# A change to a kernel

A Trainium2 kernel in Tile for eight cores. Each change is traced through the code before it is run; then its result is given, and at the end why.

## The inputs

From the reference program:

~~~python
kernel_name = 'mk_seq_postln_d2_jaxref_r4_4c2688'
~~~

The reference program's inputs, by name, type and shape, before any split over the cores:

~~~text
L0_attn_x: bfloat16 [2, 1024, 512]
L0_attn_Wk: bfloat16 [512, 512]
L0_attn_Wv: bfloat16 [512, 512]
L0_attn_Wr: bfloat16 [512, 512]
L0_attn_Wo: bfloat16 [512, 512]
L0_attn_time_decay: bfloat16 [16, 32]
L0_attn_time_first: bfloat16 [16, 32]
L0_ffn_SU_ug: bfloat16 [512]
L0_ffn_SU_dp: bfloat16 [2048]
L0_ffn_Wscale_ug: bfloat16 [4096]
L0_ffn_Wscale_dp: bfloat16 [512]
L0_ffn_W_up: bfloat16 [2048, 512]
L0_ffn_W_gate: bfloat16 [2048, 512]
L0_ffn_W_down: bfloat16 [512, 2048]
L1_attn_qkv_w: bfloat16 [1536, 512]
L1_attn_qkv_b: bfloat16 [1536]
L1_attn_out_w: bfloat16 [512, 512]
L1_attn_out_b: bfloat16 [512]
L1_ffn_router_w: bfloat16 [8, 512]
L1_ffn_shared_gate: bfloat16 [352, 512]
L1_ffn_shared_up: bfloat16 [352, 512]
L1_ffn_shared_down: bfloat16 [512, 352]
L1_ffn_w_gate: bfloat16 [8, 352, 512]
L1_ffn_w_up: bfloat16 [8, 352, 512]
L1_ffn_w_down: bfloat16 [8, 512, 352]
~~~

## The kernel

This version passes the check below. Parts that the changes do not touch are left out, as marked.

~~~python
import math
import ml_dtypes
import numpy as np
import concourse.bass as bass
from concourse import mybir
ALL = ("core_a", "core_b", "hbm")
GRP = [list(range(8))]
F32 = mybir.dt.float32
BF = mybir.dt.bfloat16
ACT = mybir.ActivationFunctionType
ALU = mybir.AluOpType
AX = mybir.AxisListType
BFNP = ml_dtypes.bfloat16
# ... lines 14 to 47 left out
def kernel(tc, ins, outs):
# ... lines 49 to 61 left out
    c_sel = nc.inline_tensor(sel.reshape(9, 3168).astype(BFNP), name="c_sel")
# ... lines 63 to 65 left out
    ):
        def T(shape, dt=BF, name=None):
            return sb.tile(shape, dt, name=name)
        cursor = {}
        def O_(region, shape, dt=BF, name=None, at=None):
            size = int(np.prod(shape[1:])) * (4 if dt == F32 else 2)
            size = (size + 31) // 32 * 32
            base = REGION[region] + (cursor.get(region, 0) if at is None else at)
            if at is None:
                cursor[region] = cursor.get(region, 0) + size
            return ov_pool.tile(shape, dt, name=name, offset=base)
        chain = []
        def bcast(dst, src, pattern, form):
            with tc.collective(replica_groups=GRP, shared_outs=[dst], sems=1, stream=len(chain)) as cc:
                (recv,) = cc.sems
                inc = cc.remote_dma_broadcast_einops(dst, src, remote_sem=recv, **{form: pattern})
                cc.wait_inc(recv, inc, acquire=[dst])
# ... lines 83 to 91 left out
        ld = nc.sync.dma_start
        idle = T([128, 512], BF, "idle")
        nc.vector.memset(idle[:], 0.0)
        tdff = T([128, 4], F32, "tdff")
# ... lines 96 to 98 left out
        ld(out=consts[:], in_=c_const[:, :])
        ident = consts[:, 0:128]
        had = consts[:, 128:384].rearrange("p (a b) -> p a b", a=2)
        tri_t = consts[:, 384:512]
        wkvr = O_("early", [128, 3, 512], BF, "wkvr")
        ld(out=wkvr[:, 0, :], in_=ins["L0_attn_Wk"][:, :])
        x_at = cursor["early"]
        x = O_("early", [128, 8, 512], BF, "x")
        xv = ins["L0_attn_x"][0].rearrange("(n p) h -> p n h", p=128)
        for n in range(2):
            ld(out=x[:, 2 * n : 2 * n + 2, :], in_=xv[:, 2 * n : 2 * n + 2, :])
        tdf = T([128, 2], BF, "tdf")
        ld(out=tdf[:, 0:1], in_=ins["L0_attn_time_decay"].rearrange("h (s o) -> (h s) o", o=1))
        ld(out=tdf[:, 1:2], in_=ins["L0_attn_time_first"].rearrange("h (s o) -> (h s) o", o=1))
        ld(out=wkvr[:, 1, :], in_=ins["L0_attn_Wv"][:, :])
        ld(out=wkvr[:, 2, :], in_=ins["L0_attn_Wr"][:, :])
        for n in range(2, 4):
            ld(out=x[:, 2 * n : 2 * n + 2, :], in_=xv[:, 2 * n : 2 * n + 2, :])
        wo_r = O_("early", [64, 512], BF, "wo_r")
        ld(out=wo_r[:], in_=ins["L0_attn_Wo"][:, :])
        gu_r = O_("early", [128, 2, 2, 512], BF, "gu_r")
        for g, k in enumerate(("L0_ffn_W_gate", "L0_ffn_W_up")):
            ld(out=gu_r[:, g, :, :], in_=ins[k].rearrange("(a p) h -> p a h", p=128))
        wd_r = O_("early", [64, 2048], BF, "wd_r")
        ld(out=wd_r[:], in_=ins["L0_ffn_W_down"][:, :])
        moe_r = O_("ffn", [88, 2, 4, 512], BF, "moe_r", at=48 * 1024)
        moe_h = O_("ext", [44, 2, 512], BF, "moe_h")
        for g, (wk, sk) in enumerate((("L1_ffn_w_gate", "L1_ffn_shared_gate"), ("L1_ffn_w_up", "L1_ffn_shared_up"))):
            ld(out=moe_r[:, g, :, :], in_=ins[wk][0].rearrange("(a p) h -> p a h", p=88))
            ld(out=moe_h[:, g, :], in_=ins[sk][:, :])
        qkv_r = O_("ext", [64, 3, 512], BF, "qkv_r")
        ld(
            out=qkv_r[:],
            in_=ins["L1_attn_qkv_w"].rearrange("(a p) h -> p a h", p=512)[bass.ds(pid * 64, 64), :, :],
        )
        md_r = O_("ext", [64, 8, 396], BF, "md_r")
        ld(out=md_r[:, :, 0:352], in_=ins["L1_ffn_w_down"].rearrange("e h i -> h e i"))
        ld(out=md_r[:, :, 352:396], in_=ins["L1_ffn_shared_down"].rearrange("h (e i) -> h e i", e=8))
        vecs = T([52, 128], BF, "vecs")
        ld(out=vecs[48:52, :], in_=ins["L0_ffn_SU_ug"].rearrange("(n p) -> n p", p=128))
        ld(out=vecs[0:32, :], in_=ins["L0_ffn_Wscale_ug"].rearrange("(n p) -> n p", p=128))
        ld(out=vecs[32:48, :], in_=ins["L0_ffn_SU_dp"].rearrange("(n p) -> n p", p=128))
        wsdp = T([64, 1], BF, "wsdp")
        ld(out=wsdp[:], in_=ins["L0_ffn_Wscale_dp"].rearrange("(n o) -> n o", o=1))
        ow_r = O_("ext", [64, 512], BF, "ow_r")
        ld(out=ow_r[:], in_=ins["L1_attn_out_w"][:, :])
        rt_r = T([8, 512], BF, "rt_r")
        ld(out=rt_r[:], in_=ins["L1_ffn_router_w"][:, :])
        xres = O_("early", [128, 2, 512], BF, "xres")
        ld(
            out=xres[:], in_=ins["L0_attn_x"][0, bass.ds((pid % 4) * 256, 256), :].rearrange("(t p) h -> p t h", p=128)
# ... lines 150 to 163 stand in the diff
        eps5 = T([128, 1], F32, "eps5")
        nc.gpsimd.memset(eps5[:], 1e-5)
        eps6 = T([128, 1], F32, "eps6")
        nc.gpsimd.memset(eps6[:], 1e-6)
        with tc.manual_schedule(engines=ORDERED), tc.psum_pool(name="psA", bufs=1) as psA:
            def bank(dt=F32, name="bk"):
                if dt == F32:
                    return psA.tile([128, 512], F32, name=name, tag="bk", bufs=8)
                return psA.tile([128, 1024], BF, name=name, tag="bk", bufs=8)
            def V_(out, in_):
                nc.vector.tensor_copy(out, in_)
            def A_(out, in_):
                nc.scalar.copy(out, in_)
            def keep_busy(dst, n):
                for _ in range(n):
                    nc.tensor.matmul(dst, idle[:, 0:128], idle[:], start=True, stop=True)
            keep_busy(bank(F32, "warm")[:], 7)
            wT = O_("early", [128, 3, 4, 128], BF, "wT")
            xT = O_("early", [128, 4, 1024], BF, "xT")
            rw = O_("early", [128, 2, 4, 256], BF, "rw")
            wt_s = O_("early", [128, 1024], F32, "wt_s")
            wv_s = O_("early", [128, 1024], F32, "wv_s")
            den = O_("early", [128, 1024], F32, "den")
            num = O_("early", [128, 1024], F32, "num")
            th = O_("early", [128, 1024], BF, "th")
            gu_s = O_("early", [128, 2, 2, 4, 128], BF, "gu_s")
            def prep_w(n, cp):
                pt = bank(BF, "ptw")
                for k in range(4):
                    nc.tensor.transpose(pt[:, k * 128 : (k + 1) * 128], wkvr[:, n, k * 128 : (k + 1) * 128], ident)
                cp(wT[:, n].rearrange("p k o -> p (k o)"), pt[:, 0:512])
            def prep_x(n0, cp):
                pt = bank(BF, "ptx")
                for j in range(2):
                    for k in range(4):
                        nc.tensor.transpose(
                            pt[:, (k * 2 + j) * 128 : (k * 2 + j + 1) * 128],
                            x[:, n0 + j, k * 128 : (k + 1) * 128],
                            ident,
# ... lines 203 to 208 left out
            def proj(half, n):
                sl = slice(half * 512, half * 512 + 512)
                pk = bank(F32, f"p{n}")
                for k in range(4):
                    nc.tensor.matmul(pk[:], wT[:, n, k, :], xT[:, k, sl], start=(k == 0), stop=(k == 3))
                if n == 0:
                    nc.scalar.activation(wt_s[:, sl], pk[:], ACT.Exp)
                if n == 2:
# ... lines 217 to 244 stand in the diff
            prep_x(0, V_)
            nc.scalar.activation(tdff[:, 2:3], tdf[:, 0:1], ACT.Exp)
            nc.scalar.activation(tdff[:, 0:1], tdff[:, 2:3], ACT.Exp, scale=-1.0)
            nc.scalar.activation(tdff[:, 1:2], tdf[:, 1:2], ACT.Exp)
            prep_x(2, A_)
            prep_w(1, V_)
            prep_w(2, V_)
            prep_x(4, V_)
            prep_x(6, A_)
            proj(0, 0)
            pv0 = proj(0, 1)
            proj(0, 2)
            mix(0, pv0)
            h4 = _hadamard(4)
            def gu_t(k, cp):
                pt = bank(BF, "ptgu")
                for g in range(2):
                    for hf in range(2):
                        c0 = (g * 2 + hf) * 128
                        nc.tensor.transpose(pt[:, c0 : c0 + 128], gu_r[:, g, hf, k * 128 : (k + 1) * 128], ident)
                cp(
                    gu_s[:, :, :, k, :].rearrange("p h g i -> p g h i"),
                    pt[:, 0:512].rearrange("p (g h i) -> p g h i", g=2, h=2),
                )
            proj(1, 0)
            wo_s = O_("early", [128, 4, 64], BF, "wo_s")
            pt = bank(BF, "ptwo")
            for k in range(4):
                nc.tensor.transpose(pt[:, k * 64 : (k + 1) * 64], wo_r[:, k * 128 : (k + 1) * 128], ident[0:64, 0:64])
# ... lines 274 to 297 stand in the diff
            GU = [O_("ffn", [128, 8, 1024], BF, f"GU{hf}") for hf in range(2)]
            for hf in range(2):
                bcast(GU[hf][:], gu_s[:, hf].rearrange("p g k i -> p (g k i)"), "R p f -> S p R f", "repeat")
            ptv = bank(BF, "ptv")
            nc.tensor.transpose(ptv[:, 0:52], vecs[0:52, :], ident[0:52, 0:52])
            vT = T([128, 52], F32, "vT")
            su_ug = T([128, 4], F32, "su_ug")
            rtT = T([128, 4, 8], BF, "rtT")
            for k in range(4):
                nc.tensor.transpose(ptv[:, 64 + k * 8 : 72 + k * 8], rt_r[:, k * 128 : (k + 1) * 128], ident[0:8, 0:8])
            ptwd = bank(BF, "ptwd")
            for j in range(16):
                nc.tensor.transpose(ptwd[:, j * 64 : (j + 1) * 64], wd_r[:, j * 128 : (j + 1) * 128], ident[0:64, 0:64])
            ptq = bank(BF, "ptq")
            for k in range(4):
                for a in range(3):
                    c0 = k * 192 + a * 64
                    nc.tensor.transpose(ptq[:, c0 : c0 + 64], qkv_r[:, a, k * 128 : (k + 1) * 128], ident[0:64, 0:64])
                c0 = 768 + k * 64
                nc.tensor.transpose(ptq[:, c0 : c0 + 64], ow_r[:, k * 128 : (k + 1) * 128], ident[0:64, 0:64])
            ptm = {}
            for g in range(2):
                for kk in range(2):
                    pt = bank(BF, "ptm")
                    for k2 in range(2):
                        ks = slice((kk * 2 + k2) * 128, (kk * 2 + k2 + 1) * 128)
                        for a in range(4):
                            c0 = k2 * 400 + a * 88
                            nc.tensor.transpose(pt[:, c0 : c0 + 88], moe_r[:, g, a, ks], ident[0:88, 0:88])
                        c0 = k2 * 400 + 352
                        nc.tensor.transpose(pt[:, c0 : c0 + 44], moe_h[:, g, ks], ident[0:44, 0:44])
# ... lines 329 to 331 left out
            for part in range(2):
                pt = bank(BF, "ptmd")
                for j in range(16 if part == 0 else 9):
                    b = part * 16 + j
                    w = min(128, 3168 - b * 128)
                    nc.tensor.transpose(pt[0:w, j * 64 : (j + 1) * 64], mdf[:, b * 128 : b * 128 + w], ident[0:64, 0:64])
                ptmd.append(pt)
            A_(vT[:], ptv[:, 0:52])
            A_(su_ug[:], ptv[:, 48:52])
# ... lines 341 to 346 stand in the diff
            A_(wsB[:], pb[:, 0:64])
            qkv_s = T([128, 4, 192], BF, "qkv_s")
            ow_s = T([128, 4, 64], BF, "ow_s")
            A_(qkv_s[:].rearrange("p k i -> p (k i)"), ptq[:, 0:768])
            A_(ow_s[:].rearrange("p k o -> p (k o)"), ptq[:, 768:1024])
            mg_s = [T([128, 4, 396], BF, f"mg_s{g}") for g in range(2)]
            for g in range(2):
                for kk in range(2):
                    (A_, V_)[kk](
                        mg_s[g][:, 2 * kk : 2 * kk + 2, :],
# ... lines 357 to 395 stand in the diff
            def sm(dt=F32, name="sm"):
                if dt == F32:
                    return ps.tile([128, 512], F32, name=name, tag="sm", bufs=2)
                return ps.tile([128, 1024], BF, name=name, tag="sm", bufs=2)
            def accum(t, name):
                return ps.tile([128, 512], F32, name=name, tag=f"acc{t}", bufs=1)
# ... lines 402 to 407 left out
            def rstd_dve(mv):
                v, y0, a, y1 = mv[:, 4:5], mv[:, 5:6], mv[:, 6:7], mv[:, 7:8]
                nc.vector.tensor_scalar(v, mv[:, 1:2], 1e-5, 256.0, ALU.add, ALU.mult)
                nc.vector.tensor_scalar(
                    y0.bitcast(mybir.dt.int32), v.bitcast(mybir.dt.int32), -0.5, float(0x5F3759DF), ALU.mult, ALU.add
                )
                nc.vector.scalar_tensor_tensor(a, y0, v, y0, ALU.mult, ALU.mult)
                nc.vector.scalar_tensor_tensor(y1, a, 3.0, y0, ALU.subtract, ALU.mult)
                nc.vector.scalar_tensor_tensor(a, y1, v, y1, ALU.mult, ALU.mult)
                nc.vector.scalar_tensor_tensor(mv[:, 2:3], a, 12.0, y1, ALU.subtract, ALU.mult)
            def rstd_act(mv):
                nc.scalar.activation(mv[:, 4:5], mv[:, 1:2], ACT.Ln, bias=eps5[:])
                nc.scalar.activation(mv[:, 2:3], mv[:, 4:5], ACT.Exp, scale=-0.5)
            def ln_apply(mv, pre, dst_bf):
                nc.vector.tensor_scalar(dst_bf, pre, mv[:, 0:1], mv[:, 2:3], ALU.subtract, ALU.mult)
            def ln_f32(mv, pre, dst_f32):
                nc.vector.scalar_tensor_tensor(mv[:, 3:4], mv[:, 0:1], -1.0, mv[:, 2:3], ALU.mult, ALU.mult)
                nc.scalar.activation(dst_f32, pre, ACT.Identity, bias=mv[:, 3:4], scale=mv[:, 2:3])
            def xb_tile(name):
                return sb.tile([128, 512], BF, name=name, tag="xb", bufs=2)
            def transpose_tokens(src, name):
                dst = sb.tile([128, 4, 128], BF, name=name + "T", tag="xTt", bufs=4)
                pt = sm(BF, "pt" + name)
                for k in range(4):
                    nc.tensor.transpose(pt[:, k * 128 : (k + 1) * 128], src[:, k * 128 : (k + 1) * 128], ident)
                nc.vector.tensor_copy(dst[:].rearrange("p k j -> p (k j)"), pt[:, 0:512])
                return dst
            pre = [T([128, 512], F32, f"pre{t}") for t in range(2)]
            x1 = [T([128, 512], F32, f"x1_{t}") for t in range(2)]
            x2 = [T([128, 512], F32, f"x2_{t}") for t in range(2)]
# ... lines 438 to 440 left out
            def wo_mm(t):
                po = sm(F32, "po")
                nc.tensor.matmul(po[:], ident, xres[:, t, :], start=True, stop=False)
# ... lines 444 to 449 left out
            QKV = T([128, 4, 8, 192], BF, "QKV")
            OW = T([128, 8, 256], BF, "OW")
# ... lines 452 to 454 left out
            def ffn_up(t, j):
                if j == 0:
                    acc[t] = accum(t, f"acc{t}")
                pgu = big("pgu")
                sil = [sb.tile([128, 128], BF, name="sil", tag="sil", bufs=12) for m in range(4)]
                hT[t][j] = O_("ffn", [128, 4, 128], BF, f"hT{t}{j}", at=48 * 1024 + (t * 4 + j) * 1024)
# ... lines 461 to 472 left out
                for m in range(4):
                    hf, R = order[4 * j + m]
                    ia = 2 * R + hf
                    nc.scalar.activation(
                        sil[m][:], pgu[:, 0, m * 128 : (m + 1) * 128], ACT.Silu, scale=vT[:, 16 + ia : 17 + ia]
                    )
                for m in range(4):
                    hf, R = order[4 * j + m]
                    ia = 2 * R + hf
                    nc.vector.scalar_tensor_tensor(
                        hT[t][j][:, m, :],
                        pgu[:, 1, m * 128 : (m + 1) * 128],
                        wsu[:, ia : ia + 1],
                        sil[m][:],
                        ALU.mult,
                        ALU.mult,
# ... lines 489 to 493 left out
            def ffn_ln(t):
                nc.vector.tensor_tensor(pre[t][:], acc[t][:], x1[t][:], ALU.add)
                x2b = xb_tile("x2b")
                mv = ln_stats(pre[t][:])
                (rstd_dve, rstd_act)[t](mv)
                ln_apply(mv, pre[t][:], x2b[:])
# ... lines 500 to 528 stand in the diff
                signed = sb.tile([128, 4, 128], BF, name="x1sT", tag="xTt", bufs=4)
                pt = ps.tile([128, 1024], BF, name="ptx1", tag="acc0", bufs=1)
                for k in range(4):
                    nc.tensor.transpose(pt[:, k * 128 : (k + 1) * 128], src[:, k * 128 : (k + 1) * 128], ident)
                for k in range(4):
                    nc.vector.tensor_scalar(
                        signed[:, k, :], pt[:, k * 128 : (k + 1) * 128], su_ug[:, k : k + 1], None, ALU.mult
                    )
                return signed
            def had_mm(signed):
                ph = ps.tile([128, 512], F32, name="ph", tag="acc1", bufs=1)
                for a in range(4):
                    for a2 in range(4):
                        s = 0 if h4[a, a2] > 0 else 1
                        nc.tensor.matmul(
                            ph[:, a * 128 : (a + 1) * 128], had[:, s, :], signed[:, a2, :], start=(a2 == 0), stop=(a2 == 3)
                        )
                dst = sb.tile([128, 4, 128], BF, name="x1T", tag="xTt", bufs=4)
                nc.scalar.activation(
# ... lines 548 to 566 stand in the diff
            WD = O_("ffn", [128, 8, 1024], BF, "WD")
            bcast(WD[:], wd_s[:].rearrange("p a o -> p (a o)"), "R p f -> S p R f", "repeat")
            WDv = WD[:].rearrange("p r (a o) -> p a r o", a=16)
            bcast(QKV[:], qkv_s[:], "R p k i -> S p k R i", "repeat")
            bcast(OW[:], ow_s[:].rearrange("p k o -> p (k o)"), "R p f -> S p R f", "repeat")
            ffn_up(0, 1)
            MG = [O_("moe", [128, 4, 8, 396], BF, f"MG{g}") for g in range(2)]
            bcast(MG[0][:], mg_s[0][:], "R p k i -> S p k R i", "repeat")
# ... lines 575 to 578 left out
                ffn_down(0, j)
            x2b, mv0 = ffn_ln(0)
            ffn_up(1, 1)
            ffn_down(1, 0)
            x2T0 = transpose_tokens(x2b, "x2")
# ... lines 584 to 589 stand in the diff
            bcast(MG[1][:], mg_s[1][:], "R p k i -> S p k R i", "repeat")
            kT = [O_("late", [64, 8, 128], BF, f"kT{t}", at=t * 2048) for t in range(2)]
            def k_rows(t):
                for b in range(2):
                    nc.vector.tensor_copy(kT[t][:, b * 4 : b * 4 + 4, :], QKM[t][64:128, b * 4 : b * 4 + 4, 0:128])
            sc = 1.0 / math.sqrt(32.0)
# ... lines 596 to 600 left out
            for t in range(2):
                for n, bk in enumerate(BANKS[t]):
                    c = 0
                    for j, s0 in bk:
                        for s in range(s0, 4):
                            where[t][(j, s)] = (n, c)
                            c += 128
# ... lines 608 to 614 stand in the diff
                for j, s0 in BANKS[t][n]:
                    w = (4 - s0) * 128
                    for h in range(2):
                        hp = slice(h * 32, h * 32 + 32)
                        nc.tensor.matmul(
                            pss[:, h, c : c + w],
                            kT[j % 2][hp, b * 4 + j // 2, :],
                            QKM[t][hp, b * 4 + s0 : b * 4 + 4, 0:128],
                            start=True,
                            stop=True,
                            tile_position=(h * 32, 0),
                        )
# ... lines 627 to 641 stand in the diff
                    last = 2 * s + t
                    for j in range(last + 1):
                        n, c = where[t][(j, s)]
                        nc.tensor.matmul(
                            pv[:, s, h, 0:33],
                            P[n][:, h, c : c + 128],
# ... lines 648 to 651 left out
            def normalise(t, b, pvt):
                pv = pvt[:, 0:272].rearrange("p (s h d) -> p s h d", s=4, h=2)
                rec = sb.tile([128, 4, 2], F32, name="rec", tag="rec", bufs=2)
                nc.vector.reciprocal(rec[:], pv[:, :, :, 32])
# ... lines 656 to 658 left out
                nc.vector.scalar_tensor_tensor(in_rng[t][:, b * 8 : b * 8 + 8], recf, 1e25, in_lo[:], ALU.is_lt, ALU.mult)
                nc.vector.tensor_tensor(
                    o_s[t][:, b * 4 : b * 4 + 4, :, :],
                    pv[:, :, :, 0:32],
                    rec[:].unsqueeze(3).to_broadcast([128, 4, 2, 32]),
                    ALU.mult,
                )
            in_rng = [T([128, 16], BF, f"in_rng{t}") for t in range(2)]
            count = [T([1, 1], mybir.dt.int32, f"count{t}") for t in range(2)]
            def count_rows(t):
                pct = sm(F32, "pct")
                nc.tensor.matmul(pct[0:1, 0:16], ones[:, 0:1], in_rng[t][:], start=True, stop=True)
                with nc.allow_low_precision("a count up to 2048 is exact"):
                    nc.vector.tensor_reduce(count[t][:], pct[0:1, 0:16], AX.X, ALU.add)
            def exact_attention(t):
# ... lines 674 to 678 left out
                with tc.If(good < 2048):
                    L = 36 * 1024 + 512
                    neg = O_("late", [128, 2, 128], BF, f"neg{t}", at=L)
                    kA = O_("late", [64, 2, 4, 128], BF, f"kA{t}", at=L + 512)
                    qA = O_("late", [64, 512], BF, f"qA{t}", at=L + 2560)
                    Pj = O_("late", [128, 8, 512], BF, f"Pj{t}", at=L + 3584)
                    oA = O_("late", [33, 512], BF, f"oA{t}", at=L + 11776)
                    st = O_("late", [128, 8], F32, f"st{t}", at=L + 12800)
                    nm = O_("late", [128, 4], BF, f"nm{t}", at=L + 12832)
                    rc = O_("late", [128, 4], F32, f"rc{t}", at=L + 12864)
                    nc.vector.tensor_tensor(neg[:, 0, :], tri_t, ident, ALU.subtract)
                    nc.vector.tensor_scalar(neg[:, 0, :], neg[:, 0, :], -1e30, None, ALU.mult)
# ... lines 691 to 695 left out
                    for b in range(2):
                        for h in range(2):
# ... lines 698 to 719 left out
                            nc.vector.tensor_scalar(nm[:], st[:, 0:4], -1.0, None, ALU.mult)
                            pt = sm(BF, "ptn")
                            for s in range(4):
                                nc.tensor.transpose(pt[0:1, s * 128 : s * 128 + 128], nm[:, s : s + 1], ident)
# ... lines 724 to 730 left out
                            for j, s0 in js:
                                pss = accum(j % 2, "psk")
# ... lines 733 to 735 left out
                                if j % 2 == t:
                                    dg = pss[:, s0 * 128 : s0 * 128 + 128]
                                    nc.vector.tensor_tensor(dg, dg, neg[:, 1, :], ALU.add)
                                nc.scalar.activation(Pj[:, j, s0 * 128 : 512], pss[:, s0 * 128 : 512], ACT.Exp, scale=sc)
                            pv = sm(F32, "pvk")
                            for j, s0 in js:
                                nc.tensor.matmul(
                                    pv[0:33, s0 * 128 : 512],
# ... lines 744 to 748 left out
                            nc.vector.tensor_copy(oA[:], pv[0:33, :])
                            pt = sm(BF, "pto")
                            for s in range(4):
                                nc.tensor.transpose(pt[:, s * 34 : s * 34 + 33], oA[:, s * 128 : s * 128 + 128], ident[0:33, 0:33])
                            pv = pt[:, 0:136].rearrange("p (s d) -> p s d", s=4)
                            nc.vector.reciprocal(rc[:], pv[:, :, 32])
                            nc.vector.tensor_tensor(
                                o_s[t][:, b * 4 : b * 4 + 4, h, :],
                                pv[:, :, 0:32],
                                rc[:].unsqueeze(2).to_broadcast([128, 4, 32]),
                                ALU.mult,
                            )
            def o_exchange(t):
                bcast(O[t][:], o_s[t][:].rearrange("p s h d -> p s (h d)"), "R p S d -> S p R d", "rearrange")
            OWv = OW[:].rearrange("p r (k o) -> p k r o", k=4)
            x3 = x1
# ... lines 765 to 771 stand in the diff
            def out_ln(t, po2):
                nc.vector.tensor_tensor(pre[t][:], po2[:], x2[t][:], ALU.add)
                x3b = xb_tile("x3b")
                mv = ln_stats(pre[t][:])
# ... lines 776 to 784 stand in the diff
                plg = sm(F32, "plg")
                for k in range(4):
                    nc.tensor.matmul(plg[:, 0:8], x3T[t][:, k, :], rtT[:, k, :], start=(k == 0), stop=(k == 3))
                lg = sb.tile([128, 8], F32, name="lg", tag="lg", bufs=2)
                m8 = sb.tile([128, 8], F32, name="m8", tag="m8", bufs=2)
# ... lines 790 to 794 left out
                nc.vector.tensor_scalar(ex[:, 9:10], m8[:, 0:1], -1.0, None, ALU.mult)
                nc.scalar.activation(ex[:, 0:8], lg[:], ACT.Exp, bias=ex[:, 9:10], accum_out=ex[:, 8:9])
                nc.vector.reciprocal(ex[:, 8:9], ex[:, 8:9])
                nc.vector.scalar_tensor_tensor(mk[:], lg[:], m8[:, 1:2], ex[:, 0:8], ALU.is_ge, ALU.mult)
                nc.vector.tensor_scalar(comb[:], mk[:], ex[:, 8:9], None, ALU.mult)
                return comb
            def comb_rows(t, comb):
                pt = sm(BF, "ptc")
                nc.tensor.transpose(pt[0:8, 0:128], comb[:], ident)
                nc.vector.tensor_copy(combT[t][0:8, :], pt[0:8, 0:128])
            hE = [O_("late", [128, 26, 128], BF, f"hE{t}", at=4096 + t * 10240) for t in range(2)]
# ... lines 806 to 809 left out
            def moe_mm(t, j):
# ... lines 811 to 813 left out
                pgu = big("pge")
# ... lines 815 to 825 left out
                nc.scalar.activation(tg[0:w, 0:n], pgu[0:w, 0, 0:n], ACT.Tanh, scale=0.5)
                return bs, w, n, pgu, tg
            def moe_gate(t, j, state):
                bs, w, n, pgu, tg = state
                pc = sm(F32, "pc")
                for m, b in enumerate(bs):
                    nc.tensor.matmul(
                        pc[0:w, m * 128 : (m + 1) * 128], sel_t[:, b * 128 : b * 128 + w], combT[t][:], start=True, stop=True
                    )
                nc.vector.scalar_tensor_tensor(tg[0:w, 0:n], tg[0:w, 0:n], 1.0, pc[0:w, 0:n], ALU.add, ALU.mult)
                nc.vector.tensor_tensor(
# ... lines 837 to 839 left out
                    ALU.mult,
# ... lines 841 to 843 left out
            def moe_down(t, j):
                if j == 0:
                    accE[t] = accum(t, f"accE{t}")
# ... lines 847 to 850 left out
            def finish(t):
                nc.vector.scalar_tensor_tensor(pre[t][:], x3[t][:], 2.0, accE[t][:], ALU.mult, ALU.add)
# ... lines 853 to 857 left out
                for c in range(parts):
                    cs = slice(c * w, c * w + w)
                    ln_apply(mv, pre[t][:, cs], y[:, cs])
                    Y = O_("late", [128, 8, w], BF, f"Y{t}{c}", at=(20 * 1024 + 768, c * 4096)[t])
                    bcast(Y[:], y[:, cs], "R p f -> S p R f", "repeat")
                    for r in range(0, 8, 4):
                        nc.sync.dma_start(out=ov[t][:, r : r + 4, cs], in_=Y[:, r : r + 4, :])
# ... lines 865 to 872 stand in the diff
                        pvt[u] = accum(u % 2, "pvt")
                    value_rows(*units[u], Ps[u], pvt[u], s)
                if 3 in rows_:
# ... lines 876 to 890 stand in the diff
            k_rows(1)
            ln_f32(mv1, pre[1][:], x2[1][:])
            S_(0, 2)
            S_(0, 3)
            S_(1, 2)
            V_rows(0, (0, 1))
            S_(1, 3)
            V_rows(0, (2, 3))
            S_(2, 0)
            V_rows(1, (0, 1, 2))
            S_(2, 1)
            V_rows(1, (3,))
            S_(2, 2)
            count_rows(0)
            S_(2, 3)
            exact_attention(0)
            o_exchange(0)
            bcast(MD[1][:], md_s[:, 12:25, :].rearrange("p b o -> p (b o)"), "R p f -> S p R f", "repeat")
            S_(2, 4)
            S_(3, 0)
            V_rows(2, (0, 1))
            S_(3, 1)
            oT0 = transpose_tokens(O[0][:].rearrange("p r d -> p (r d)"), "O")
            V_rows(2, (2,))
            S_(3, 2)
            po2 = out_mm(0, oT0)
            V_rows(2, (3,))
            S_(3, 3)
            S_(3, 4)
            x3b, mv0 = out_ln(0, po2)
            ln_f32(mv0, pre[0][:], x3[0][:])
            V_rows(3, (0, 1))
# ... lines 923 to 934 stand in the diff
            moe_down(0, 0)
            oT1 = transpose_tokens(O[1][:].rearrange("p r d -> p (r d)"), "O")
            moe_up(0, 2)
            moe_down(0, 1)
            x3b1, mv1 = out_ln(1, out_mm(1, oT1))
# ... lines 940 to 957 left out
            nc.scalar.preload_act_table_set("natural_log_exp_and_others")
            moe_down(1, 6)
            finish(1)
~~~

## The check

Each version is built for the chip and then run in the instruction-level simulator with its race detector on. The run must end, and the outputs must be finite and agree with the reference within bounds. A version can fail by a data race, a semaphore race, a deadlock, NaN or inf, wrong values, a read of memory that it has not written, or a refusal by the build. The simulator fills memory that was never written with NaN and refuses most reads of bytes that still belong to an earlier tile. Tile gives a tile its slot at its first write; tiles of one tag take their slots in the order in which the code first writes them, while other ready work may be reordered; a deadlock over slots is found when the kernel is built.

## Change 1, to the kernel above

~~~diff
--- before.py
+++ after.py
@@ -150,14 +150,16 @@
         )
         rope = T([128, 256], F32, "rope")
         ld(out=rope[:], in_=c_rope[:, bass.ds((pid % 4) * 256, 256)])
-        rows = T([1, 1024], BF, "rows")
-        ld(out=rows[:, 0:512], in_=ins["L1_attn_qkv_b"][1024:1536].rearrange("(o n) -> o n", o=1))
-        ld(out=rows[:, 512:1024], in_=ins["L1_attn_out_b"].rearrange("(o n) -> o n", o=1))
-        brow = T([1, 8, 2, 64], BF, "brow")
+        rows = T([128, 1024], BF, "rows")
+        nc.gpsimd.memset(rows[:], 0.0)
+        ld(out=rows[0:1, 0:512], in_=ins["L1_attn_qkv_b"][1024:1536].rearrange("(o n) -> o n", o=1))
+        ld(out=rows[0:1, 512:1024], in_=ins["L1_attn_out_b"].rearrange("(o n) -> o n", o=1))
+        brow = T([128, 128], BF, "brow")
+        nc.gpsimd.memset(brow[:], 0.0)
         for a in range(2):
             ld(
-                out=brow[:, :, a, :],
-                in_=ins["L1_attn_qkv_b"][a * 512 : a * 512 + 512].rearrange("(o s d) -> o s d", o=1, s=8),
+                out=brow[0:8, a * 64 : a * 64 + 64],
+                in_=ins["L1_attn_qkv_b"][a * 512 : a * 512 + 512].rearrange("(s d) -> s d", s=8),
             )
         ones = T([128, 128], BF, "ones")
         nc.gpsimd.memset(ones[:], 1.0)
@@ -217,28 +219,32 @@
                     nc.scalar.activation(th[:, sl], pk[:], ACT.Tanh, scale=0.5)
                 return pk
             def mix(half, pv):
+                mixb_den(half)
                 mixa(half, pv)
-                mixb(half)
+                mixb_num(half)
             def mixa(half, pv):
+                sl = slice(half * 512, half * 512 + 512)
+                nc.vector.tensor_tensor(wv_s[:, sl], wt_s[:, sl], pv[:], ALU.mult)
+            def mixb_den(half):
                 sl = slice(half * 512, half * 512 + 512)
                 nc.vector.tensor_scalar(wt_s[:, sl], wt_s[:, sl], em10, e10, ALU.max, ALU.min)
                 if half == 0:
                     nc.vector.tensor_scalar(wt_s[:, 0:1], wt_s[:, 0:1], tdff[:, 1:2], None, ALU.mult)
-                nc.vector.tensor_tensor(wv_s[:, sl], wt_s[:, sl], pv[:], ALU.mult)
-            def mixb(half):
+                dec = tdff[:, 0:1].to_broadcast([128, 512])
+                i0 = 0.0 if half == 0 else den[:, 511:512]
+                nc.vector.tensor_tensor_scan(den[:, sl], dec, wt_s[:, sl], i0, ALU.mult, ALU.add)
+            def mixb_num(half):
                 sl = slice(half * 512, half * 512 + 512)
                 dec = tdff[:, 0:1].to_broadcast([128, 512])
-                i0 = 0.0 if half == 0 else den[:, 511:512]
                 i1 = 0.0 if half == 0 else num[:, 511:512]
-                nc.vector.tensor_tensor_scan(den[:, sl], dec, wt_s[:, sl], i0, ALU.mult, ALU.add)
                 nc.vector.tensor_tensor_scan(num[:, sl], dec, wv_s[:, sl], i1, ALU.mult, ALU.add)
             def inv(half):
                 sl = slice(half * 512, half * 512 + 512)
-                nc.scalar.activation(wt_s[:, sl], den[:, sl], ACT.Ln, bias=eps6[:])
-                nc.scalar.activation(wt_s[:, sl], wt_s[:, sl], ACT.Exp, scale=-1.0)
+                nc.scalar.activation(den[:, sl], den[:, sl], ACT.Ln, bias=eps6[:])
+                nc.scalar.activation(den[:, sl], den[:, sl], ACT.Exp, scale=-1.0)
             def gated(half):
                 sl = slice(half * 512, half * 512 + 512)
-                nc.vector.tensor_tensor(wv_s[:, sl], num[:, sl], wt_s[:, sl], ALU.mult)
+                nc.vector.tensor_tensor(wv_s[:, sl], num[:, sl], den[:, sl], ALU.mult)
                 nc.vector.scalar_tensor_tensor(rv[:, sl], th[:, sl], 1.0, wv_s[:, sl], ALU.add, ALU.mult)
                 nc.vector.tensor_copy(rv2[:, sl], rv[:, sl])
             prep_w(0, V_)
@@ -274,24 +280,19 @@
             nc.scalar.activation(wo_s[:].rearrange("p k o -> p (k o)"), pt[:, 0:256], ACT.Copy, scale=0.5)
             WO = O_("early", [128, 8, 256], BF, "WO")
             bcast(WO[:], wo_s[:].rearrange("p k o -> p (k o)"), "R p f -> S p R f", "repeat")
-            pv1 = proj(1, 1)
-            gu_t(0, A_)
-            gu_t(1, A_)
-            mixa(1, pv1)
-            gu_t(2, V_)
-            gu_t(3, V_)
             proj(1, 2)
             nc.scalar.preload_act_table_set("natural_log_exp_and_others")
+            pv1 = proj(1, 1)
+            mixb_den(1)
+            mixa(1, pv1)
+            mixb_num(1)
             inv(0)
-            wsf = T([64, 1], F32, "wsf")
-            nc.vector.tensor_scalar(wsf[:], wsdp[:], 1.0 / math.sqrt(2048.0), None, ALU.mult)
-            diag = T([64, 64], F32, "diag")
-            nc.vector.tensor_scalar(diag[:], ident[0:64, 0:64], wsf[:, 0:1], None, ALU.mult)
-            onesf = T([64, 128], F32, "onesf")
-            nc.gpsimd.memset(onesf[:], 1.0)
-            mixb(1)
+            inv(1)
+            gu_t(0, V_)
+            gu_t(1, V_)
             gated(0)
-            inv(1)
+            gu_t(2, A_)
+            gu_t(3, A_)
             gated(1)
             RWD = O_("early", [128, 8, 256], BF, "RWD")
             bcast(RWD[:], rw[:].rearrange("p a q f -> p (a q) f"), "R p S f -> S p R f", "rearrange")
@@ -341,6 +342,12 @@
             A_(rtT[:].rearrange("p k e -> p (k e)"), ptv[:, 64:96])
             wdT = O_("early", [128, 1024], BF, "wdT")
             A_(wdT[:], ptwd[:])
+            wsf = T([64, 1], F32, "wsf")
+            nc.vector.tensor_scalar(wsf[:], wsdp[:], 1.0 / math.sqrt(2048.0), None, ALU.mult)
+            diag = T([64, 64], F32, "diag")
+            nc.vector.tensor_scalar(diag[:], ident[0:64, 0:64], wsf[:, 0:1], None, ALU.mult)
+            onesf = T([64, 128], F32, "onesf")
+            nc.gpsimd.memset(onesf[:], 1.0)
             pb = bank(F32, "pb")
             nc.tensor.matmul(pb[:, 0:64], onesf[:], diag[:], start=True, stop=True)
             wsB = T([128, 64], F32, "wsB")
@@ -357,39 +364,11 @@
                         ptm[g, kk][:, 0:800].rearrange("p (k i) -> p k i", k=2)[:, :, 0:396],
                     )
             keep_busy(bank(F32, "warm")[:], 5)
-            wdv = wdT[:].rearrange("p (ah f) -> p ah f", ah=4)
-            bt0 = O_("early", [128, 16, 64], F32, "bt0", at=x_at)
-            bt1 = O_("early", [128, 16, 64], F32, "bt1", at=x_at + 4096)
-            for ap in range(2):
-                pd = bank(F32, "pd")
-                for u in range(2):
-                    for a2 in range(4):
-                        s = 0 if h4[ap * 2 + u, a2] > 0 else 1
-                        nc.tensor.matmul(
-                            pd[:, u * 256 : (u + 1) * 256], had[:, s, :], wdv[:, a2, :], start=(a2 == 0), stop=(a2 == 3)
-                        )
-                nc.vector.tensor_tensor(
-                    bt0[:, ap * 8 : ap * 8 + 8, :],
-                    pd[:].rearrange("p (j o) -> p j o", o=64),
-                    wsB[:].unsqueeze(1).to_broadcast([128, 8, 64]),
-                    ALU.mult,
-                )
             md_s = T([128, 25, 64], BF, "md_s")
             nc.gpsimd.memset(md_s[:, 24, :], 0.0)
             A_(md_s[:, 0:16, :].rearrange("p b o -> p (b o)"), ptmd[0][:])
             A_(md_s[:, 16:24, :].rearrange("p b o -> p (b o)"), ptmd[1][:, 0:512])
             A_(md_s[0:96, 24, :], ptmd[1][0:96, 512:576])
-            wd_s = O_("early", [128, 16, 64], BF, "wd_s")
-            def wd_stage(s, cur, nxt):
-                d = 1 << s
-                cv = cur[:].rearrange("p (n two d) o -> p n two d o", two=2, d=d)
-                nv = nxt[:].rearrange("p (n two d) o -> p n two d o", two=2, d=d)
-                nc.vector.tensor_tensor(nv[:, :, 0], cv[:, :, 0], cv[:, :, 1], ALU.add)
-                nc.gpsimd.tensor_tensor(nv[:, :, 1], cv[:, :, 0], cv[:, :, 1], ALU.subtract)
-            wd_stage(0, bt0, bt1)
-            wd_stage(1, bt1, wd_s)
-            wsu = T([128, 16], F32, "wsu")
-            nc.vector.tensor_tensor(wsu[:], vT[:, 0:16], vT[:, 32:48], ALU.mult)
         with tc.manual_schedule(engines=ORDERED), tc.psum_pool(name="psB", bufs=1, reuse_waits="tile") as ps:
             def big(name="big"):
                 return ps.tile([128, 2, 512], F32, name=name, tag="big", bufs=2)
@@ -500,29 +479,38 @@
                 return x2b, mv
             QKM = [O_("msg", [128, 8, 196], BF, f"QKM{t}") for t in range(2)]
             qk_s = [O_("msg", [128, 8, 196], BF, f"qk_s{t}") for t in range(2)]
+            qkv_ps = [None, None]
+            def qkv_bias(t):
+                pq, pvp = big("pq"), accum(t, "pvp")
+                for half in range(2):
+                    nc.tensor.matmul(
+                        pq[:, half],
+                        brow[:],
+                        ident[:, half * 4 : half * 4 + 4].unsqueeze(2).to_broadcast([128, 4, 128]),
+                        start=True,
+                        stop=False,
+                    )
+                nc.tensor.matmul(pvp[:], ones[:], rows[:, 0:512], start=True, stop=False)
+                qkv_ps[t] = (pq, pvp)
             def qkv(t, x2T):
                 v34 = qk_s[t][:, :, 128:196].rearrange("p s (h d) -> p s h d", h=2)
                 nc.gpsimd.memset(qk_s[t][:, :, 128:196], 1.0)
+                pq, pvp = qkv_ps[t]
                 for half in range(2):
-                    pq = sm(F32, "pq")
                     for s4 in range(4):
                         S = half * 4 + s4
-                        dst = pq[:, s4 * 128 : (s4 + 1) * 128]
+                        dst = pq[:, half, s4 * 128 : (s4 + 1) * 128]
                         for k in range(4):
-                            nc.tensor.matmul(dst, QKV[:, k, S, 0:128], x2T[:, k, :], start=(k == 0), stop=False)
-                        nc.tensor.matmul(
-                            dst, brow[:, S].rearrange("o a d -> o (a d)"), ones[0:1, :], start=False, stop=True
-                        )
+                            nc.tensor.matmul(dst, QKV[:, k, S, 0:128], x2T[:, k, :], start=False, stop=(k == 3 and s4 == 3))
                     nc.vector.tensor_tensor(
                         qk_s[t][:, half * 4 : half * 4 + 4, 0:128],
-                        pq[:].rearrange("p (s f) -> p s f", s=4),
+                        pq[:, half].rearrange("p (s f) -> p s f", s=4),
                         rope[:, t * 128 : (t + 1) * 128].unsqueeze(1).to_broadcast([128, 4, 128]),
                         ALU.mult,
                     )
-                pvp = accum(t, "pvp")
-                for k in range(4):
-                    nc.tensor.matmul(pvp[:], x2T[:, k, :], QKV[:, k, :, 128:192], start=(k == 0), stop=False)
-                nc.tensor.matmul(pvp[:], ones[0:1, :], rows[:, 0:512], start=False, stop=True)
+                    if half == 0:
+                        for k in range(4):
+                            nc.tensor.matmul(pvp[:], x2T[:, k, :], QKV[:, k, :, 128:192], start=False, stop=(k == 3))
                 nc.scalar.copy(v34[:, :, :, 0:32], pvp[:].rearrange("p (s h d) -> p s h d", s=8, h=2))
                 bcast(QKM[t][:], qk_s[t][:], "R p S f -> S p R f", "rearrange")
             def had_t(src):
@@ -548,19 +536,53 @@
                     dst[:].rearrange("p k j -> p (k j)"), ph[:], ACT.Copy, scale=1.0 / math.sqrt(512.0)
                 )
                 return dst
+            wdv = wdT[:].rearrange("p (ah f) -> p ah f", ah=4)
+            bt0 = O_("early", [128, 16, 64], F32, "bt0", at=x_at)
+            bt1 = O_("early", [128, 16, 64], F32, "bt1", at=x_at + 4096)
+            pdt = []
+            def wd_mm():
+              pdt.append(big("pd"))
+              for ap in range(2):
+                for u in range(2):
+                    for a2 in range(4):
+                        s = 0 if h4[ap * 2 + u, a2] > 0 else 1
+                        nc.tensor.matmul(
+                            pdt[0][:, ap, u * 256 : (u + 1) * 256], had[:, s, :], wdv[:, a2, :], start=(a2 == 0), stop=(a2 == 3)
+                        )
+            def wd_scale(ap):
+                nc.vector.tensor_tensor(
+                    bt0[:, ap * 8 : ap * 8 + 8, :],
+                    pdt[0][:, ap].rearrange("p (j o) -> p j o", o=64),
+                    wsB[:].unsqueeze(1).to_broadcast([128, 8, 64]),
+                    ALU.mult,
+                )
+            wd_s = O_("early", [128, 16, 64], BF, "wd_s")
+            def wd_stage(s, cur, nxt):
+                d = 1 << s
+                cv = cur[:].rearrange("p (n two d) o -> p n two d o", two=2, d=d)
+                nv = nxt[:].rearrange("p (n two d) o -> p n two d o", two=2, d=d)
+                nc.vector.tensor_tensor(nv[:, :, 0], cv[:, :, 0], cv[:, :, 1], ALU.add)
+                nc.gpsimd.tensor_tensor(nv[:, :, 1], cv[:, :, 0], cv[:, :, 1], ALU.subtract)
             po0, po1 = wo_mm(0), wo_mm(1)
+            wd_mm()
             x1b0, x1b1 = xb_tile("x1b"), xb_tile("x1b")
             mv0 = ln_stats(po0[:])
             rstd_act(mv0)
             mv1 = ln_stats(po1[:])
             rstd_act(mv1)
             ln_apply(mv0, po0[:], x1b0[:])
+            wsu = T([128, 16], F32, "wsu")
+            nc.vector.tensor_tensor(wsu[:], vT[:, 0:16], vT[:, 32:48], ALU.mult)
             sg0 = had_t(x1b0)
             ln_apply(mv1, po1[:], x1b1[:])
+            wd_scale(0)
             nc.scalar.preload_act_table_set("silu_and_others")
             x1T[0] = had_mm(sg0)
             ln_f32(mv0, po0[:], x1[0][:])
             sg1 = had_t(x1b1)
+            wd_scale(1)
+            wd_stage(0, bt0, bt1)
+            wd_stage(1, bt1, wd_s)
             ffn_up(0, 0)
             x1T[1] = had_mm(sg1)
             ln_f32(mv1, po1[:], x1[1][:])
@@ -584,6 +606,7 @@
             ln_f32(mv0, pre[0][:], x2[0][:])
             ffn_up(1, 2)
             ffn_down(1, 1)
+            qkv_bias(0)
             qkv(0, x2T0)
             ffn_up(1, 3)
             ffn_down(1, 2)
@@ -608,7 +631,16 @@
                     assert c == 512
             o_s = [O_("late", [128, 8, 2, 32], BF, f"o_s{t}", at=24 * 1024 + t * 1024) for t in range(2)]
             O = [O_("late", [128, 8, 64], BF, f"O{t}", at=26 * 1024 + t * 1024) for t in range(2)]
-            def score_tile(t, b, n, P):
+            def mask_tile(t, n, Pn):
+                if t == 0 and n == 1:
+                    diag = Pn[:].rearrange("p h (c f) -> p h c f", f=128)[:, :, 0:4:3, :]
+                    nc.vector.tensor_tensor(
+                        diag, diag, tri_t.unsqueeze(1).unsqueeze(1).to_broadcast([128, 2, 2, 128]), ALU.mult
+                    )
+                elif n < 3 + t:
+                    diag = Pn[:, :, 0:128]
+                    nc.vector.tensor_tensor(diag, diag, tri_t.unsqueeze(1).to_broadcast([128, 2, 128]), ALU.mult)
+            def score_tile(t, b, n, P, mask=True):
                 u = t * 2 + b
                 pss = big("pss")
                 c = 0
@@ -627,15 +659,9 @@
                     c += w
                 Pn = O_("late", [128, 2, 512], BF, f"P{u}{n}", at=4096 + (u % 2) * 10240 + n * 2048)
                 nc.scalar.activation(Pn[:], pss[:], ACT.Exp, scale=sc)
-                if t == 0 and n == 1:
-                    diag = Pn[:].rearrange("p h (c f) -> p h c f", f=128)[:, :, 0:4:3, :]
-                    nc.vector.tensor_tensor(
-                        diag, diag, tri_t.unsqueeze(1).unsqueeze(1).to_broadcast([128, 2, 2, 128]), ALU.mult
-                    )
-                elif n < 3 + t:
-                    diag = Pn[:, :, 0:128]
-                    nc.vector.tensor_tensor(diag, diag, tri_t.unsqueeze(1).to_broadcast([128, 2, 128]), ALU.mult)
                 P.append(Pn)
+                if mask:
+                    mask_tile(t, n, Pn)
             def value_rows(t, b, P, pvt, s):
                 pv = pvt[:, 0:272].rearrange("p (s h d) -> p s h d", s=4, h=2)
                 for h in range(2):
@@ -765,7 +791,7 @@
             x3T = [None, None]
             def out_mm(t, oT):
                 po2 = sm(F32, "po2")
-                nc.tensor.matmul(po2[:], ones[0:1, :], rows[:, 512:1024], start=True, stop=False)
+                nc.tensor.matmul(po2[:], ones[:], rows[:, 512:1024], start=True, stop=False)
                 for k in range(4):
                     nc.tensor.matmul(po2[:], oT[:, k, :], OWv[:, k], start=False, stop=(k == 3))
                 return po2
@@ -776,9 +802,10 @@
                 (rstd_act, rstd_dve)[t](mv)
                 ln_apply(mv, pre[t][:], x3b[:])
                 return x3b, mv
-            sel_t = O_("late", [9, 3168], BF, "sel_t", at=30 * 1024)
-            ld(out=sel_t[:], in_=c_sel[:, :])
-            combT = [T([9, 128], BF, f"combT{t}") for t in range(2)]
+            sel_t = O_("late", [128, 3168], BF, "sel_t", at=30 * 1024)
+            nc.gpsimd.memset(sel_t[:], 0.0)
+            ld(out=sel_t[0:9, :], in_=c_sel[:, :])
+            combT = [T([128, 128], BF, f"combT{t}") for t in range(2)]
             for t in range(2):
                 nc.gpsimd.memset(combT[t][:], 1.0)
             def router(t):
@@ -865,8 +892,10 @@
             units = [(0, 0), (0, 1), (1, 0), (1, 1)]
             Ps = [[] for _ in units]
             pvt = [None] * 4
-            def S_(u, n):
-                score_tile(*units[u], n, Ps[u])
+            def S_(u, n, mask=True):
+                score_tile(*units[u], n, Ps[u], mask)
+            def M_(u, n):
+                mask_tile(units[u][0], n, Ps[u][n])
             def V_rows(u, rows_):
                 for s in rows_:
                     if s == 0:
@@ -876,15 +905,19 @@
                     normalise(*units[u], pvt[u])
             k_rows(0)
             nc.scalar.preload_act_table_set("natural_log_exp_and_others")
-            S_(0, 0)
+            S_(0, 0, False)
+            keep_busy(sm(F32, "warm")[:], 3)
             ffn_down(1, 3)
             x2b1, mv1 = ffn_ln(1)
-            S_(0, 1)
-            S_(1, 0)
-            warm = sm(F32, "warm")
-            for _ in range(5):
-                nc.tensor.matmul(warm[:], idle[:, 0:128], idle[:], start=True, stop=True)
+            M_(0, 0)
+            S_(0, 1, False)
+            S_(1, 0, False)
+            qkv_bias(1)
+            keep_busy(sm(F32, "warm")[:], 5)
             x2T1 = transpose_tokens(x2b1, "x2")
+            M_(0, 1)
+            M_(1, 0)
+            keep_busy(sm(F32, "warm")[:], 2)
             qkv(1, x2T1)
             S_(1, 1)
             bcast(MD[0][:], md_s[:, 0:12, :].rearrange("p b o -> p (b o)"), "R p f -> S p R f", "repeat")
@@ -923,12 +956,12 @@
             x3T[0] = transpose_tokens(x3b, "x3")
             comb0 = router(0)
             V_rows(3, (2, 3))
+            nc.scalar.preload_act_table_set("exp_and_others")
             st0 = moe_mm(0, 0)
             count_rows(1)
             comb_rows(0, comb0)
             exact_attention(1)
             o_exchange(1)
-            nc.scalar.preload_act_table_set("exp_and_others")
             st1 = moe_mm(0, 1)
             moe_gate(0, 0, st0)
             moe_gate(0, 1, st1)
~~~

### Trace

1. Hunks in order.
 - Loads: `rows` and `brow` become 128-partition tiles, zeroed on GpSimd, then loaded over rows 0 and 0:8.
 - Mix: `mixa`/`mixb` are split into `mixb_den`, `mixa`, `mixb_num`; `inv` now works in place in `den`; `gated` reads `den`.
 - First-layer tail: `proj(1, 2)` precedes `proj(1, 1)`, `inv(0)` and `inv(1)` are adjacent, and the copy engines of `gu_t` change.
 - `wsf`, `diag`, `onesf` move down to just before `pb`.
 - The `pd`, `bt0`, `bt1`, `wd_s`, `wsu` work moves from pool psA into psB, with `pd` becoming one two-bank tile of tag `big`.
 - QKV: new `qkv_bias` opens the groups; `pq` moves from tag `sm` to `big`.
 - Scores: `mask_tile` is split from `score_tile`.
 - `out_mm` uses `ones[:]`; `sel_t` and `combT` get 128 partitions.
 - Schedule: deferred masks, extra `keep_busy`, `qkv_bias(1)`, an earlier `exp_and_others` preload.

2. Bias loads. `brow[0:8, a * 64 : a * 64 + 64]` receives bias[a*512 + s*64 + d] at row s, column a*64+d. All 128 rows were zeroed by `nc.gpsimd.memset(brow[:], 0.0)`, so a K=128 matmul reads no unwritten byte. The memset and the loads overlap in bytes, which is a write-after-write that Tile orders. Per partition `rows` keeps 2048 bytes and `brow` falls from 2048 to 256.

3. Does the bias matmul give the old values? With stationary `brow[:]` and moving `ident[:, half*4 : half*4+4]` broadcast to [128,4,128], out[m, s, j] = sum over k of brow[k, m]·ident[k, half*4+s] = brow[half*4+s, m]. For half 1, s 3 this is row 7, the bias of S=7 at m = a*64+d. The old code contracted `brow[:, S]` as (a d) against a row of ones, the same number. For `pvp`, `ones[:]` against `rows[:, 0:512]` sums 128 rows of which only row 0 is non-zero; `out_mm` is alike. The moving free size is 4*128 = 512, which fits one bank.

4. Do the written-bits permit the new accumulation? The Trainium skill's PSUM page says a `first_mm` matmul clears the bits of the whole bank and sets them on the columns it writes. `start=True` in `qkv_bias` covers all 512 columns of `pq[:, half]`, and each half is its own 2 KiB bank. Every later matmul is `start=False`: for half 0, s4 0, k 0 it adds onto the bias; for s4 3, k 3 it also carries `stop`. The three earlier slices never carry `stop`, but that page records no observable effect of `last_mm` on hardware. No second `start=True` touches these banks before the DVE read. This closes.

5. The in-place `inv`. Question: does `inv(0)` destroy the seed `den[:, 511:512]` that half 1 needs? The order is `mixb_den(1)`, `mixa(1)`, `mixb_num(1)`, `inv(0)`, so the scan of half 1 reads column 511 before Ln overwrites it, and Tile carries this write-after-read. In `mix(0, pv0)` the clamp and the first-column scale happen in `mixb_den` before `mixa` reads `wt_s`, as formerly. `gated` overwrites `wv_s` only after `mixb_num` of the same half has read it. `inv(1)` touches columns 512:1024 only. The result matches: num · exp(-ln(den+1e-6)).

6. Activation sets here. Tanh of `proj(1, 2)` is issued before `preload_act_table_set("natural_log_exp_and_others")`; Exp of `proj(1, 0)` is earlier; the printed part of `proj` shows no activation for n=1. `gu_t(2, A_)` is a copy, which the skill's ScalarE page places in every set.

7. psA banks. `ptv`, `ptwd`, `ptq`, four `ptm`, two `ptmd` make nine tiles of tag `bk` against 8 slots. The ninth waits for `ptv`, whose readers are ACT copies `A_(vT...)`, `A_(su_ug...)`, `A_(rtT...)`; none of these needs a later PE instruction. `pb` then waits for `ptwd`, freed by `A_(wdT[:], ptwd[:])`. `diag`, `wsf` and `onesf` are written before the `pb` matmul and depend on nothing from it. No cycle.

8. The moved `wd` work. `wd_mm` follows `wo_mm(0), wo_mm(1)`, which hold both `sm` slots; `pd` takes one `big` slot, and `had_t`/`had_mm` use `acc0`/`acc1`. `wd_scale(0)` and `wd_scale(1)` precede `ffn_up(0, 0)`, whose `pgu` takes the other `big` slot; `ffn_up(0, 1)` gets the slot of `pd` once `wd_scale(1)` has read it. Columns: ap 1, u 1 writes `pdt[0][:, 1, 256:512]`; its `start` clears bits of a finished group only. `wd_s` is complete after `wd_stage(1, bt1, wd_s)` and `bcast(WD[:], wd_s...)` comes later. `wsu` is assigned before `ffn_up(0, 0)` is called.
 Does a later `bt0` meet another overlay? It sits at `x_at`, on `x`, dead after `prep_x`. Between the old and new places the printed code writes no new overlay tile of region "early"; lines 444 to 449 are left out. The GU broadcast stood before it in both versions.

9. `qkv_bias(0)`. `big`: `pq` follows `pgu` tiles already consumed by ACT and DVE. `acc0`: the previous owner `acc[0]` was read by `ffn_ln(0)`. `qkv(0)` consumes both at once, before `ffn_up(1, 3)`.

10. `qkv_bias(1)`, the tightest spot. `big` order is pss(0,0), pss(0,1), pss(1,0), pq. Slot 0 returns after the Exp of (0,0), slot 1 after the Exp of (0,1), which `pq` takes. Between bias and `qkv(1)` no other `big` is taken. `acc1` belonged to `acc[1]`, last read by `ffn_ln(1)`, placed above. DVE at that point waits on PE `ffn_down(1, 3)`, issued before. After `qkv(1)`, `S_(1, 1)` takes pss(1,0)'s slot; `pvt[0]` takes `acc0` after `pvp` of t=0; `pvt[1]` takes `acc1` after t=1. No wait points forward.

11. `sm` with the extra `warm` tiles. Each is written by PE from `idle`, zeroed at the start, and never read, so it is released by PE itself. With two slots and `x2T1`'s `pt` read by DVE, nothing blocks.

12. Deferred masks. `M_(0, 0)`, `M_(0, 1)`, `M_(1, 0)` index `Ps` entries already appended. The first reader is `V_rows(0, (0, 1))`, later, so every diagonal is masked once; the other calls default to `mask=True`. (0,1) takes the `0:4:3` branch through `units[0][0] == 0`.

13. Router selection. `sel_t` ends at 30720 + 6336 = 37056 bytes, below L = 37376. Rows 9:128 are zero, and `combT` is all ones below row 8, so added products are 0·1. The memset covers every row before the load of 0:9. Could GpSimd block on an overlay there? Region bases are left out; the early tiles shown have their last readers above this line.

14. The moved `exp_and_others` preload. What follows is Tanh in `moe_mm` and Exp in `exact_attention(1)`; the ScalarE page lists both in that set. `out_ln(1, ...)` takes `rstd_dve`, so no Ln follows before the later natural-log preload among the printed lines.

15. Weighing. No fault was found. The riskiest new access is the accumulation into `pq` opened far ahead by `qkv_bias(1)`; it closes on the full-bank `start=True` and on the absence of any other `big` tile before `qkv(1, x2T1)`. What remains open is the unseen region table around `sel_t` and `bt0`. The version is expected to pass.

Verdict before the run: it passes the check (chance of passing: 86 in 100).

### Result

The version passed the check.

## Why change 1 passed

A near version read memory that it had not written, or went out of bounds:

~~~text
concourse.bass_interp.WorkerFailure: Worker process crashed during simulation: 1 (exit code 1), 2 (exit code 1), 3 (exit code 1), 6 (exit code 1), 7 (exit code 1)
Worker 1 raised RuntimeError: Attempt to read data for sbuf tensor gu_s_193 (id: 38) accessed memory that's partially uninitialized
(The other workers' errors are in this exception's `raised`, and on stderr.)
~~~

From that version to this one:

~~~diff
--- before.py
+++ after.py
@@ -155,10 +155,10 @@
         ld(out=rows[0:1, 0:512], in_=ins["L1_attn_qkv_b"][1024:1536].rearrange("(o n) -> o n", o=1))
         ld(out=rows[0:1, 512:1024], in_=ins["L1_attn_out_b"].rearrange("(o n) -> o n", o=1))
-        brow = T([128, 8, 2, 64], BF, "brow")
+        brow = T([128, 128], BF, "brow")
         nc.gpsimd.memset(brow[:], 0.0)
         for a in range(2):
             ld(
-                out=brow[0:1, :, a, :],
-                in_=ins["L1_attn_qkv_b"][a * 512 : a * 512 + 512].rearrange("(o s d) -> o s d", o=1, s=8),
+                out=brow[0:8, a * 64 : a * 64 + 64],
+                in_=ins["L1_attn_qkv_b"][a * 512 : a * 512 + 512].rearrange("(s d) -> s d", s=8),
             )
         ones = T([128, 128], BF, "ones")
@@ -292,4 +292,6 @@
             gu_t(1, V_)
             gated(0)
+            gu_t(2, A_)
+            gu_t(3, A_)
             gated(1)
             RWD = O_("early", [128, 8, 256], BF, "RWD")
@@ -298,6 +300,4 @@
             for hf in range(2):
                 bcast(GU[hf][:], gu_s[:, hf].rearrange("p g k i -> p (g k i)"), "R p f -> S p R f", "repeat")
-            gu_t(2, A_)
-            gu_t(3, A_)
             ptv = bank(BF, "ptv")
             nc.tensor.transpose(ptv[:, 0:52], vecs[0:52, :], ident[0:52, 0:52])
@@ -483,9 +483,9 @@
             def qkv_bias(t):
                 pq, pvp = big("pq"), accum(t, "pvp")
-                for S in range(8):
+                for half in range(2):
                     nc.tensor.matmul(
-                        pq[:, S // 4, (S % 4) * 128 : (S % 4 + 1) * 128],
-                        brow[:, S].rearrange("o a d -> o (a d)"),
-                        ones[:],
+                        pq[:, half],
+                        brow[:],
+                        ident[:, half * 4 : half * 4 + 4].unsqueeze(2).to_broadcast([128, 4, 128]),
                         start=True,
                         stop=False,
@@ -502,5 +502,5 @@
                         dst = pq[:, half, s4 * 128 : (s4 + 1) * 128]
                         for k in range(4):
-                            nc.tensor.matmul(dst, QKV[:, k, S, 0:128], x2T[:, k, :], start=False, stop=(k == 3))
+                            nc.tensor.matmul(dst, QKV[:, k, S, 0:128], x2T[:, k, :], start=False, stop=(k == 3 and s4 == 3))
                     nc.vector.tensor_tensor(
                         qk_s[t][:, half * 4 : half * 4 + 4, 0:128],
~~~

The place where the near version broke was the source of the two GU broadcasts. `gu_t(k, cp)` fills only `gu_s[:, :, :, k, :]`, so all four calls must stand before `bcast(GU[hf][:], gu_s[:, hf]...)`. This version keeps `gu_t(2, A_)` and `gu_t(3, A_)` between `gated(0)` and `gated(1)`, ahead of both broadcasts.

The near version wrote those two calls after the loop over `hf`. Each broadcast reads 2·4·128 = 1024 elements per partition of `gu_s`. At that point only k = 0 and 1 had been written, leaving 512 of the 1024 unwritten. The message fits exactly: `gu_s_193`, "partially uninitialized".

The deciding rule comes from the code and the check. Tile orders accesses by their written order, so a write coded after a read is ordered after it and cannot supply it. The check refuses such a broadcast of unwritten bytes. The kernel before the change also had all four `gu_t` calls ahead of the broadcasts.

On a chip. No chip run of this version is shown, and a pass in the simulator leaves that open.

The trace in hindsight. The forecast was right, but no step made the ordering check that the near run exposes. Step 1 reduces the matter to "the copy engines of `gu_t` change", though the calls also move, and step 6 looks only at the activation set of `gu_t(2, A_)`. Nothing tests that k = 0 to 3 are written before `gu_s[:, hf]` is sent. Steps 4 and 10 soundly close another real risk, the written-bits of the early-opened `pq` groups; the near version opened four groups with `start=True` in each bank of `pq`, which by the PSUM rule of step 4 would have lost the bias of the first three slices, though its message reports only the unwritten read. Steps 8, 13 and 14 lean partly on left-out lines. The pass settles, for the simulator, the doubts about `bt0` and `sel_t` in step 15.

To carry over. When calls that each fill one slice of a tile are moved around a broadcast of that tile, list the slices written before the broadcast and compare them with the whole range it reads.
